# A change to a kernel

A Trainium2 kernel in raw Bass. Each change is traced through the code before it is run; then its result is given, and at the end why.

## The inputs

From the reference program:

~~~python
kernel_name = 'mk_xattn_ffn_d1_seqx_r8_7afb2b'
~~~

The reference program's inputs, by name, type and shape:

~~~text
x: float32 [4, 512, 128]
ctx_1024: float32 [4, 77, 128]
L0_xattn_Wq: float32 [128, 128]
L0_xattn_bq: float32 [128]
L0_xattn_Wk: float32 [128, 128]
L0_xattn_bk: float32 [128]
L0_xattn_Wv: float32 [128, 128]
L0_xattn_bv: float32 [128]
L0_ffn_w1: float32 [8, 512, 128]
L0_ffn_w2: float32 [8, 128, 256]
L0_ffn_router_w: float32 [8, 128]
~~~

## The kernel

This version passes the check below. Parts that the changes do not touch are left out, as marked.

~~~python
import concourse.bass as bass
from concourse import mybir
from contextlib import ExitStack
def xattn_moe_kernel(
    nc: bass.Bass,
    x_rows: bass.AP,
    x_cols: bass.AP,
    first_pack: bass.AP,
    wq_rows: bass.AP,
    later_pack: bass.AP,
    bv_row: bass.AP,
    w1_cols: bass.AP,
    w2_cols: bass.AP,
    out: bass.AP,
):
    fp32 = mybir.dt.float32
    fp32r = mybir.dt.float32r
    bf16 = mybir.dt.bfloat16
    i32 = mybir.dt.int32
    u32 = mybir.dt.uint32
    ALU = mybir.AluOpType
    ACT = mybir.ActivationFunctionType
    AX = mybir.AxisListType
    P = 128
    D = 128
    T = 512
    J = T // P
    B = x_cols.shape[1] // T
    N = B * J
    E = w1_cols.shape[1] // (4 * P)
    F = w2_cols.shape[1] // (E * D) * P
    KEYS = first_pack.shape[1] - D - 2 - E
    XW = D + E
    XV = XW + 1
    SC = KEYS + E
    EPS = 1e-5
    EARLY = 2
    MOST = E * (P - 1)
    NT_ALL = (B * 2 * T + MOST) // P
    NT_EARLY = ((EARLY + 1) * 2 * T + MOST) // P
    NSPARE = NT_ALL - B * 2 * T // P
    AFTER = [EARLY, EARLY + 1, B]
    FULL = [-(-(n * 2 * T - MOST) // P) // 2 * 2 for n in AFTER[:-1]]
    NT = [FULL[0], FULL[1] - FULL[0], NT_ALL - FULL[1]]
    G = len(NT)
    FIRST = [sum(NT[:g]) for g in range(G)]
    NPAIR = [(n + 1) // 2 for n in NT]
    PFIRST = [sum(NPAIR[:g]) for g in range(G)]
    PAIRS = sum(NPAIR)
    NTMAX = max(NT)
    W = D + 1
    CAP = B * T + P
    SPARE_ROW = E * CAP
    ROWS = SPARE_ROW + NSPARE * P
    NOWHERE = float(1 << 20)
    SEG = 2 * E
    def group_of_pair(q):
        return max(g for g in range(G) if q >= PFIRST[g])
    def tiles_of(q):
        g = group_of_pair(q)
        i = q - PFIRST[g]
        return [FIRST[g] + t for t in range(2 * i, min(2 * i + 2, NT[g]))]
    def end_of(q):
        return tiles_of(q)[-1] + 1
    def pair_of(k):
        return next(q for q in range(PAIRS) if k in tiles_of(q))
    NX = 6
    NY = 4
    NSG = 3
    NOB = 10
    W_PACK = 2
    TANH_AT = PFIRST[2] + 2
    EARLY_PAIRS = pair_of(NT_EARLY - 1) + 1
    ctx = ExitStack()
    with ctx, nc.allow_low_precision(reason="sums of whole numbers below 2**24, kept as integers"):
        def sb(name, shape, dt=fp32):
            return ctx.enter_context(nc.sbuf_tensor(name, shape, dt))
        def sem(name):
            return ctx.enter_context(nc.semaphore(name))
        fpack = sb("fpack", [D, KEYS + D + 2 + E])
        wq = sb("wq", [D, D])
        LP = (B - 1) * KEYS + D + 1 + D
# ... lines 83 to 87 left out
        at = (B - 1) * KEYS
# ... lines 89 to 92 left out
        def context(a, z):
            return fpack[:, a:z] if z <= KEYS else lpack[:, a - KEYS:z - KEYS]
# ... lines 95 to 99 left out
        ident = sb("ident", [P, P])
        centre = sb("centre", [P, P])
        ones = sb("ones", [P, P])
        ones_b = sb("ones_b", [P, P], bf16)
        before_f = sb("before_f", [P, P])
        before_b = sb("before_b", [P, P], bf16)
        half_neg = sb("half_neg", [P, J])
        zeros = sb("zeros", [P, NSPARE * W])
        iota_e = sb("iota_e", [P, E])
        iota_t = sb("iota_t", [P, NTMAX])
        iota_row = sb("iota_row", [P, NTMAX])
        under = sb("under", [P, SEG, SEG])
        weight = sb("weight", [P, SEG])
        act_warm = sb("act_warm", [P, 1])
        wq_mean = sb("wq_mean", [D, 1])
        wq_scaled = sb("wq_scaled", [D, D])
        wq_c = sb("wq_c", [D, D])
        bq_rep = sb("bq_rep", [D, P])
        bv_rep = sb("bv_rep", [D, KEYS])
# ... lines 119 to 151 left out
        left = sb("left", [P, G - 1, E])
# ... lines 153 to 160 left out
        n_seg = sb("n_seg", [P, SEG])
        r_seg = sb("r_seg", [P, SEG])
        ahead_p = sb("ahead_p", [P, G, SEG, SEG])
        ahead = sb("ahead", [P, G, SEG])
        end = sb("end", [P, G, SEG])
        off = sb("off", [P, G, SEG + 1])
        gap = sb("gap", [P, G, SEG])
        ge = sb("ge", [P, G, NTMAX, SEG])
        ge_w = sb("ge_w", [P, NTMAX, SEG])
        gap_p = sb("gap_p", [P, G, NTMAX, SEG])
        gap_s = sb("gap_s", [P, G, NTMAX])
        tab_e = sb("tab_e", [P, G * NTMAX], i32)
        tab_r = sb("tab_r", [P, G * NTMAX], i32)
        dist = sb("dist", [P, N, E])
        dist_r = sb("dist_r", [P, N, E])
        tanh_h = sb("tanh_h", [P, N, E])
        den = sb("den", [P, N, E])
        rden = sb("rden", [P, N, E])
        prob = sb("prob", [P, N, E])
# ... lines 180 to 192 left out
        part2 = sb("part2", [P, N, D])
        res = sb("res", [P, B, J, D])
        x_sorted = nc.dram_tensor("x_sorted", (ROWS, W), fp32).ap()
        y_tok = nc.dram_tensor("y_tok", (2 * N * P, D), fp32).ap()
        bank = [ctx.enter_context(nc.psum_tensor(f"bank{i}", [P, T], fp32)) for i in range(8)]
        h_ps, xT_ps, yT_ps, o_ps = bank[0:2], bank[2], bank[3], bank[4]
        k_ps, w_ps, m_ps, cb_ps = bank[0], bank[1], bank[2], bank[3]
        eT_ps, av_ps, v_ps = bank[6], bank[7], bank[7]
        def sc_of(b):
            return bank[(5, 4, 0, 5)[b]]
        def av_of(b, j):
            return av_ps[:, j * XV:(j + 1) * XV] if j < J - 1 else sc_of(b)[:, J * SC:J * SC + XV]
        def v_of(i):
            return v_ps[0:KEYS, 0:2 * XW] if i == 0 else w_ps[0:KEYS, P:P + 2 * XW]
        def pos_of(b):
            return sc_of(b)[:, 0:(J + 1) * E].rearrange("p (j e) -> p j e", e=E)
        s_fpack, s_wq, s_lpack, s_bv = sem("s_fpack"), sem("s_wq"), sem("s_lpack"), sem("s_bv")
        s_rows = [sem(f"s_rows{b}") for b in range(B)]
        s_cols = [sem(f"s_cols{b}") for b in range(B)]
        s_w1 = [sem(f"s_w1_{i}") for i in range(E // W_PACK)]
        s_w2 = sem("s_w2")
# ... lines 214 to 217 left out
        s_under0, s_under, s_pad, s_zeros, s_weight0, s_weight, s_homes = (
            sem("s_under0"), sem("s_under"), sem("s_pad"), sem("s_zeros"), sem("s_weight0"), sem("s_weight"),
            sem("s_homes"))
# ... lines 221 to 224 left out
        s_m_ps, s_m, s_cb_ps, s_cb, s_v_ps, s_v = (
            sem("s_m_ps"), sem("s_m"), sem("s_cb_ps"), sem("s_cb"), sem("s_v_ps"), sem("s_v"))
# ... lines 227 to 231 left out
        s_eT_ps, s_eT, s_av, s_x2 = sem("s_eT_ps"), sem("s_eT"), sem("s_av"), sem("s_x2")
        s_st2, s_mv2, s_veps2, s_rstd2, s_nb2, s_xn_v, s_xn_a = (
            sem("s_st2"), sem("s_mv2"), sem("s_veps2"), sem("s_rstd2"), sem("s_nb2"), sem("s_xn_v"), sem("s_xn_a"))
        s_srt, s_sel, s_pick, s_pos, s_slote, s_row0, s_slotp, s_slots = (
            sem("s_srt"), sem("s_sel"), sem("s_pick"), sem("s_pos"), sem("s_slote"), sem("s_row0"), sem("s_slotp"),
            sem("s_slots"))
        s_full, s_rest, s_fillr, s_rowtab, s_tabe, s_tabr = (
            sem("s_full"), sem("s_rest"), sem("s_fillr"), sem("s_rowtab"), sem("s_tabe"), sem("s_tabr"))
        s_scat = [sem(f"s_scat{b}") for b in range(B)]
        s_dist, s_distr, s_tanh, s_den, s_rden, s_prob, s_psum, s_rpsum, s_comb = (
            sem("s_dist"), sem("s_distr"), sem("s_tanh"), sem("s_den"), sem("s_rden"), sem("s_prob"), sem("s_psum"),
            sem("s_rpsum"), sem("s_comb"))
        s_xt = [sem(f"s_xt{i}") for i in range(NX)]
        s_xT_ps, s_xh, s_xl, s_h, s_sg, s_y = (
            sem("s_xT_ps"), sem("s_xh"), sem("s_xl"), sem("s_h"), sem("s_sg"), sem("s_y"))
        s_yT_ps, s_yT, s_o, s_ob = sem("s_yT_ps"), sem("s_yT"), sem("s_o"), sem("s_ob")
# ... lines 248 to 251 left out
        def loaded(q):
            return 16 * sum(len(tiles_of(p)) for p in range(q % NX, q + 1, NX))
        def back(q_end, i):
            return 16 * sum(len(tiles_of(q)) for q in range(q_end) if q % NOB == i)
        block = ctx.enter_context(nc.Block())
        KEY_PARTS = [(0, KEYS), (KEYS, B * KEYS)]
        def bcast(ap, n):
            return ap.unsqueeze(2).to_broadcast([ap.shape[0], ap.shape[1], n])
        def load_results(eng, b, q_end):
# ... lines 261 to 266 left out
        def _(sp):
            def load_rows(b):
                sp.dma_start(x[:, b * J:(b + 1) * J, 0:D],
                             x_rows[:, b * J * D:(b + 1) * J * D].rearrange("p (j d) -> p j d", d=D)
                             ).then_inc(s_rows[b], 16)
            def load_cols(b):
                sp.dma_start(xT[:, b, :], x_cols[:, b * T:(b + 1) * T]).then_inc(s_cols[b], 16)
            def load_w1(i):
                n = W_PACK * 2 * F
                sp.dma_start(w1_raw[:, i * W_PACK:(i + 1) * W_PACK, :].rearrange("p e f -> p (e f)"),
                             w1_cols[:, i * n:(i + 1) * n]).then_inc(s_w1[i], 16)
            def fill_spare():
                sp.wait_ge(s_zeros, 1)
                sp.dma_start(x_sorted[SPARE_ROW:ROWS, :].rearrange("(p n) d -> p (n d)", n=NSPARE), zeros[:]
                             ).then_inc(s_spare, 16)
            def fill_pads(first, n):
                sp.wait_ge(s_fillr, 1)
                for e in range(first, first + n):
                    row = sp.value_load(fill_r[0:1, e:e + 1], min_val=0, max_val=ROWS - P)
                    sp.dma_start(x_sorted[bass.ds(row, P), :], zeros[:, 0:W]).then_inc(s_pads, 16)
            def load_pair(q):
                g = group_of_pair(q)
                if q >= NX:
                    sp.wait_ge(s_xT_ps, q - NX + 1)
                    sp.wait_ge(s_home, q - NX + 1)
                for i, k in enumerate(tiles_of(q)):
                    slot = g * NTMAX + k - FIRST[g]
                    row = sp.value_load(tab_r[0:1, slot:slot + 1], min_val=0, max_val=ROWS - P)
                    sp.dma_start(xt[:, q % NX, i, :], x_sorted[bass.ds(row, P), :]).then_inc(s_xt[q % NX], 16)
            def store_out(b):
                sp.wait_ge(s_res, J * (b + 1))
                sp.dma_start(out[:, b * J * D:(b + 1) * J * D],
                             res[:, b, :, :].rearrange("p j d -> p (j d)")).then_inc(s_out, 16)
            sp.dma_start(fpack[:], first_pack).then_inc(s_fpack, 16)
            sp.dma_start(wq[:], wq_rows).then_inc(s_wq, 16)
            load_rows(0)
            load_cols(0)
            sp.dma_start(lpack[:, 0:LP], later_pack).then_inc(s_lpack, 16)
            sp.dma_start(vb[:, 0:D], bv_row.to_broadcast([KEYS, D])).then_inc(s_bv, 16)
            load_rows(1)
            load_cols(1)
# ... lines 308 to 314 left out
            load_w1(3)
            sp.dma_start(w2[:], w2_cols).then_inc(s_w2, 16)
            fill_spare()
            for g in range(G):
                if g == G - 1:
                    sp.wait_ge(s_spare, 16)
                    sp.wait_ge(s_pads, 16 * E)
                sp.wait_ge(s_tabr, g + 1)
                for b in range(AFTER[g] - (EARLY if g == 0 else 1), AFTER[g]):
                    sp.wait_ge(s_scat[b], 16 * 2 * J)
                for q in range(PFIRST[g], PFIRST[g] + NPAIR[g]):
                    load_pair(q)
                    if g == 1:
                        fill_pads(E - NPAIR[1] + q - PFIRST[1], 1)
# ... lines 329 to 332 left out
            for b in range(B):
                store_out(b)
            sp.wait_ge(s_out, 16 * B)
        @block.gpsimd
        def _(pool):
            nc.gpsimd.memset(ident[:], 0.0).then_inc(s_ident0, 1)
            nc.gpsimd.memset(half_neg[:], -0.5).then_inc(s_half, 1)
            nc.gpsimd.memset(before_f[:], 1.0).then_inc(s_before0, 1)
            pool.wait_ge(s_ident0, 1)
            nc.gpsimd.affine_select(out=ident[:], in_=ident[:], compare_op=ALU.not_equal, fill=1.0, base=0,
                                    pattern=[[-1, P]], channel_multiplier=1).then_inc(s_ident, 1)
            pool.wait_ge(s_before0, 1)
            nc.gpsimd.affine_select(out=before_f[:], in_=before_f[:], compare_op=ALU.is_gt, fill=0.0, base=0,
                                    pattern=[[1, P]], channel_multiplier=-1).then_inc(s_before1, 1)
            nc.gpsimd.memset(v[:, :, XW:XV], 1.0).then_inc(s_vones, 1)
            nc.gpsimd.memset(under[:], 1.0).then_inc(s_under0, 1)
            nc.gpsimd.memset(ones_b[:], 1.0).then_inc(s_onesb, 1)
            nc.gpsimd.memset(pick[:], 0.0).then_inc(s_pad, 1)
            nc.gpsimd.memset(zeros[:], 0.0).then_inc(s_zeros, 1)
            nc.gpsimd.memset(weight[:], 1.0).then_inc(s_weight0, 1)
            pool.wait_ge(s_under0, 1)
            nc.gpsimd.affine_select(out=under[:], in_=under[:], compare_op=ALU.is_gt, fill=0.0, base=0,
                                    pattern=[[1, SEG], [-1, SEG]], channel_multiplier=0).then_inc(s_under, 1)
            pool.wait_ge(s_weight0, 1)
            nc.gpsimd.memset(weight[:].rearrange("p (h e) -> p h e", e=E)[:, :, E - 1:E], 1.0 - E
                             ).then_inc(s_weight, 1)
            nc.gpsimd.iota(iota_e[:], pattern=[[1, E]], base=0, channel_multiplier=0,
                           allow_small_or_imprecise_dtypes=True)
            nc.gpsimd.iota(row0[:, 0, :], pattern=[[CAP, E]], base=0, channel_multiplier=0,
                           allow_small_or_imprecise_dtypes=True)
            nc.gpsimd.iota(row0_127[:], pattern=[[CAP, E]], base=1 - P, channel_multiplier=0,
                           allow_small_or_imprecise_dtypes=True)
            nc.gpsimd.iota(iota_t[:], pattern=[[1, NTMAX]], base=0, channel_multiplier=0,
                           allow_small_or_imprecise_dtypes=True)
            nc.gpsimd.iota(iota_row[:], pattern=[[P, NTMAX]], base=0, channel_multiplier=0,
                           allow_small_or_imprecise_dtypes=True).then_inc(s_iota, 1)
            nc.gpsimd.iota(xn2[:, :, :, D].rearrange("p (b j) c -> p b j c", j=J),
                           pattern=[[2 * J * P, B], [P, J], [J * P, 2]], base=-int(NOWHERE), channel_multiplier=1,
                           allow_small_or_imprecise_dtypes=True).then_inc(s_homes, 1)
            def first_norm(b):
                r = slice(b * J, (b + 1) * J)
                pool.wait_ge(s_mv, J * (b + 1))
                nc.gpsimd.tensor_scalar(veps[:, r], mv[:, r, 1], EPS, None, ALU.add).then_inc(s_veps, 1)
                pool.wait_ge(s_half, 1)
                pool.wait_ge(s_veps, b + 1)
                nc.gpsimd.tensor_tensor(rstd[:, r], veps[:, r], half_neg[:], ALU.pow).then_inc(s_rstd, 1)
            def second_norm(b):
                r = slice(b * J, (b + 1) * J)
                pool.wait_ge(s_mv2, J * (b + 1))
                nc.gpsimd.tensor_scalar(veps2[:, r], mv2[:, r, 1], EPS, None, ALU.add).then_inc(s_veps2, 1)
                pool.wait_ge(s_veps2, b + 1)
                nc.gpsimd.tensor_tensor(rstd2[:, r], veps2[:, r], half_neg[:], ALU.pow).then_inc(s_rstd2, 1)
            def scatter(b, c):
                pool.wait_ge(s_homes, 1)
                pool.wait_ge(s_slots, b + 1)
                for j in range(J):
# ... lines 389 to 393 left out
                    nc.gpsimd.indirect_dma_start(
                        out=x_sorted, out_offset=bass.IndirectOffsetOnAxis(ap=slots[:, b, i:i + 1], axis=0),
                        in_=xn2[:, b * J + j, c, :], in_offset=None,
                        bounds_check=ROWS - 1).then_inc(s_scat[b], 16)
            def send_back(q):
                pool.wait_ge(s_ob, q + 1)
# ... lines 400 to 428 left out
            def move_k(i):
                a, z = KEY_PARTS[i]
                act.wait_ge(s_k_ps, i + 1)
                nc.scalar.activation(kT[:, a:z], k_ps[:, a:z], ACT.Identity, bias=bk).then_inc(s_k, 1)
# ... lines 433 to 438 left out
            def move_cb(i):
                a, z = KEY_PARTS[i]
                act.wait_ge(s_cb_ps, i + 1)
                nc.scalar.activation(cbias[:, a:z], cb_ps[:, a:z], ACT.Copy).then_inc(s_cb, 1)
# ... lines 443 to 453 left out
            def move_eT(b):
                act.wait_ge(s_eT_ps, b + 1)
                nc.scalar.activation(eT[:, b, :], eT_ps[0:KEYS, :], ACT.Copy).then_inc(s_eT, 1)
            def round_w1(e):
                act.wait_ge(s_w1[e // W_PACK], 16)
                at = e * 4 * F
                nc.scalar.activation(w1[:, at:at + 2 * F], w1_raw[:, e, :], ACT.Copy).then_inc(s_w1hi, 1)
# ... lines 461 to 466 left out
            def router_tanh():
                act.wait_ge(s_distr, 1)
                nc.scalar.activation(tanh_h[:], dist_r[:], ACT.Tanh, scale=0.5).then_inc(s_tanh, 1)
# ... lines 470 to 539 left out
        def _(dve):
# ... lines 541 to 559 left out
            def move_wr():
                dve.wait_ge(s_wr_ps, 1)
                nc.vector.tensor_copy(m[:, :, KEYS:SC], w_ps[:, 0:E].unsqueeze(1).to_broadcast([D, B, E])
                                      ).then_inc(s_wr, 1)
            def rep_bv():
                dve.wait_ge(s_lpack, 16)
                nc.vector.tensor_scalar(bv_rep[:], ones[:, 0:KEYS], bv_col, None, ALU.mult).then_inc(s_bvrep, 1)
            def move_u():
                dve.wait_ge(s_u_ps, 2)
                nc.vector.tensor_copy(u_cols, w_ps[:, E:2 * E]).then_inc(s_u, 1)
                nc.vector.tensor_copy(vb[:, D:XW], w_ps[0:KEYS, 2 * E:3 * E]).then_inc(s_bvw, 1)
# ... lines 571 to 586 left out
            def score_max(b):
                dve.wait_ge(s_score, b + 1)
                r = slice(b * J, (b + 1) * J)
                nc.vector.tensor_reduce(nmax[:, r], attn[:, r, :], AX.X, ALU.max, negate=True).then_inc(s_nmax, 1)
            def attend(b):
                dve.wait_ge(s_av, b + 1)
                n = b * J
                sums = av_ps[:, 0:(J - 1) * XV].rearrange("p (j v) -> p j v", v=XV)[:, :, XW:XV]
                nc.vector.reciprocal(rsum[:, n:n + J - 1].unsqueeze(2), sums).then_inc(s_rsum, 1)
                nc.vector.reciprocal(rsum[:, n + J - 1:n + J], av_of(b, J - 1)[:, XW:XV]).then_inc(s_rsum, 1)
                dve.wait_ge(s_rsum, 2 * (b + 1))
                dve.wait_ge(s_xw, b + 1)
                dve.wait_ge(s_rows[b], 16)
                for j in range(J):
                    nc.vector.scalar_tensor_tensor(
                        out=x2[:, n + j, :], in0=av_of(b, j)[:, 0:XW], scalar=rsum[:, n + j:n + j + 1],
                        in1=x[:, n + j, :], op0=ALU.mult, op1=ALU.add).then_inc(s_x2, 1)
# ... lines 604 to 625 left out
            def norm_bias(b):
                r = slice(b * J, (b + 1) * J)
                dve.wait_ge(s_rstd2, b + 1)
                nc.vector.scalar_tensor_tensor(out=nbias2[:, r], in0=mv2[:, r, 0], scalar=-1.0, in1=rstd2[:, r],
                                               op0=ALU.mult, op1=ALU.mult).then_inc(s_nb2, 1)
            def normalise(b):
                dve.wait_ge(s_rstd2, b + 1)
                for n in range(b * J, (b + 1) * J):
                    nc.vector.tensor_scalar(xn2[:, n, :, 0:D], x2[:, n, 0:D].unsqueeze(1).to_broadcast([P, 2, D]), mv2[:, n, 0:1], rstd2[:, n:n + 1],
                                            ALU.subtract, ALU.mult).then_inc(s_xn_v, 1)
            def place(b):
                dve.wait_ge(s_pos, b + 1)
                dve.wait_ge(s_iota, 1)
                if b >= 1:
                    dve.wait_ge(s_row0, b)
                nc.vector.tensor_tensor(slot_e[:, b, :, :], pos_of(b)[:, 0:J, :],
                                        row0[:, b, :].unsqueeze(1).to_broadcast([P, J, E]), ALU.add).then_inc(s_slote, 1)
                nc.vector.tensor_tensor(row0[:, b + 1, :], pos_of(b)[:, J, :], row0[:, b, :], ALU.add
                                        ).then_inc(s_row0, 1)
                dve.wait_ge(s_slote, b + 1)
                nc.vector.tensor_tensor(slot_p[:, b, :, :, :], pick[:, b, :, 0:J, :],
                                        slot_e[:, b, :, :].unsqueeze(1).to_broadcast([P, 2, J, E]),
                                        ALU.mult).then_inc(s_slotp, 1)
                dve.wait_ge(s_slotp, b + 1)
                nc.vector.tensor_reduce(slots[:, b, :].rearrange("p (c j) -> p c j", c=2), slot_p[:, b, :, :, :],
                                        AX.X, ALU.add).then_inc(s_slots, 1)
            def tile_rows(g, n_of, r_of, m):
                n = NT[g]
                done = 9 * g
                dve.wait_ge(s_under, 1)
                nc.vector.tensor_tensor(ahead_p[:, g, 0:m, 0:m], n_of.unsqueeze(1).to_broadcast([P, m, m]),
                                        under[:, 0:m, 0:m], ALU.mult).then_inc(s_rowtab, 1)
                dve.wait_ge(s_rowtab, done + 1)
                nc.vector.tensor_reduce(ahead[:, g, 0:m], ahead_p[:, g, 0:m, 0:m], AX.X, ALU.add).then_inc(s_rowtab, 1)
                dve.wait_ge(s_rowtab, done + 2)
                nc.vector.tensor_tensor(end[:, g, 0:m], ahead[:, g, 0:m], n_of, ALU.add).then_inc(s_rowtab, 1)
                nc.vector.scalar_tensor_tensor(out=off[:, g, 0:m], in0=ahead[:, g, 0:m], scalar=-float(P), in1=r_of,
                                               op0=ALU.mult, op1=ALU.add).then_inc(s_rowtab, 1)
                dve.wait_ge(s_rowtab, done + 4)
                nc.vector.tensor_scalar(off[:, g, m:m + 1], end[:, g, m - 1:m], -float(P), float(SPARE_ROW), ALU.mult,
                                        ALU.add).then_inc(s_rowtab, 1)
                nc.vector.tensor_tensor(ge[:, g, 0:n, 0:m], bcast(iota_t[:, 0:n], m),
                                        end[:, g, 0:m].unsqueeze(1).to_broadcast([P, n, m]), ALU.is_ge
                                        ).then_inc(s_rowtab, 1)
                dve.wait_ge(s_rowtab, done + 5)
                nc.vector.tensor_tensor(gap[:, g, 0:m], off[:, g, 1:m + 1], off[:, g, 0:m], ALU.subtract
                                        ).then_inc(s_rowtab, 1)
                dve.wait_ge(s_rowtab, done + 7)
                nc.vector.tensor_tensor(gap_p[:, g, 0:n, 0:m], ge[:, g, 0:n, 0:m],
                                        gap[:, g, 0:m].unsqueeze(1).to_broadcast([P, n, m]), ALU.mult
                                        ).then_inc(s_rowtab, 1)
                dve.wait_ge(s_rowtab, done + 8)
                nc.vector.tensor_reduce(gap_s[:, g, 0:n], gap_p[:, g, 0:n, 0:m], AX.X, ALU.add).then_inc(s_rowtab, 1)
                dve.wait_ge(s_rowtab, done + 9)
                nc.vector.scalar_tensor_tensor(out=tab_r[:, g * NTMAX:g * NTMAX + n], in0=gap_s[:, g, 0:n],
                                               scalar=off[:, g, 0:1], in1=iota_row[:, 0:n], op0=ALU.add, op1=ALU.add
                                               ).then_inc(s_tabr, 1)
            def full_tiles(g):
                done = 4 * g
                dve.wait_ge(s_row0, AFTER[g])
                nc.vector.tensor_tensor(cnt_i[:, g, :], row0[:, AFTER[g], :], row0[:, 0, :], ALU.subtract
                                        ).then_inc(s_full, 1)
                dve.wait_ge(s_full, done + 1)
                nc.vector.tensor_scalar(full[:, g, :], cnt_i[:, g, :], 7, None, ALU.logical_shift_right
                                        ).then_inc(s_full, 1)
                dve.wait_ge(s_full, done + 2)
                n_of, r_of = full[:, 0, :], row0[:, 0, :]
                if g >= 1:
                    nc.vector.tensor_tensor(n_full[:], full[:, g, :], taken[:, g - 1, :], ALU.subtract
                                            ).then_inc(s_full, 1)
                    nc.vector.scalar_tensor_tensor(out=r_full[:], in0=taken[:, g - 1, :], scalar=float(P),
                                                   in1=row0[:, 0, :], op0=ALU.mult, op1=ALU.add).then_inc(s_full, 1)
                    done = done + 2
                    dve.wait_ge(s_full, done + 2)
                    n_of, r_of = n_full[:], r_full[:]
                tile_rows(g, n_of, r_of, E)
                n = NT[g]
                nc.vector.tensor_reduce(tab_e[:, g * NTMAX:g * NTMAX + n], ge[:, g, 0:n, 0:E], AX.X, ALU.add
                                        ).then_inc(s_tabe, 1)
                nc.vector.tensor_scalar(left[:, g, :], ahead[:, g, 0:E], -1.0, float(n), ALU.mult, ALU.add
                                        ).then_inc(s_full, 1)
                dve.wait_ge(s_full, done + 3)
                if g == 0:
                    nc.vector.scalar_tensor_tensor(out=taken[:, 0, :], in0=left[:, 0, :], scalar=0.0, in1=n_of,
                                                   op0=ALU.max, op1=ALU.min).then_inc(s_full, 1)
                    done = done - 1
                else:
                    nc.vector.tensor_scalar(cnt_up[:], cnt_i[:, g, :], float(P - 1), None, ALU.add).then_inc(s_full, 1)
                    nc.vector.scalar_tensor_tensor(out=new[:, g, :], in0=left[:, g, :], scalar=0.0, in1=n_of,
                                                   op0=ALU.max, op1=ALU.min).then_inc(s_full, 1)
                    dve.wait_ge(s_full, done + 5)
                    nc.vector.tensor_tensor(taken[:, g, :], new[:, g, :], taken[:, g - 1, :], ALU.add
                                            ).then_inc(s_full, 1)
                    done = done + 1
                dve.wait_ge(s_full, done + 5)
            def fill_rows():
                dve.wait_ge(s_row0, B)
                nc.vector.tensor_copy(fill_r[:], row0[:, B, :]).then_inc(s_fillr, 1)
            def rest_sizes():
                dve.wait_ge(s_row0, B)
                nc.vector.tensor_tensor(all_up[:], row0[:, B, :], row0_127[:], ALU.subtract).then_inc(s_rest, 1)
                nc.vector.tensor_scalar(til[:], cnt_up[:], 7, None, ALU.logical_shift_right).then_inc(s_rest, 1)
                dve.wait_ge(s_rest, 2)
                nc.vector.tensor_scalar(til_all[:], all_up[:], 7, None, ALU.logical_shift_right).then_inc(s_rest, 1)
                nc.vector.tensor_tensor(low[:], til[:], taken[:, G - 2, :], ALU.max).then_inc(s_rest, 1)
                dve.wait_ge(s_rest, 4)
                nc.vector.tensor_tensor(n_seg[:, 0:E], low[:], taken[:, G - 2, :], ALU.subtract).then_inc(s_rest, 1)
                nc.vector.tensor_tensor(n_seg[:, E:SEG], til_all[:], low[:], ALU.subtract).then_inc(s_rest, 1)
                nc.vector.scalar_tensor_tensor(out=r_seg[:, 0:E], in0=taken[:, G - 2, :], scalar=float(P),
                                               in1=row0[:, 0, :], op0=ALU.mult, op1=ALU.add).then_inc(s_rest, 1)
                nc.vector.scalar_tensor_tensor(out=r_seg[:, E:SEG], in0=low[:], scalar=float(P), in1=row0[:, 0, :],
                                               op0=ALU.mult, op1=ALU.add).then_inc(s_rest, 1)
            def rest_rows():
                dve.wait_ge(s_rest, 8)
                tile_rows(G - 1, n_seg[:], r_seg[:], SEG)
            def rest_experts():
                n = NT[G - 1]
                at = (G - 1) * NTMAX
                dve.wait_ge(s_rowtab, 9 * G)
                dve.wait_ge(s_weight, 1)
                nc.vector.tensor_tensor(ge_w[:], ge[:, G - 1, :, :], weight[:].unsqueeze(1).to_broadcast([P, n, SEG]),
                                        ALU.mult).then_inc(s_rest, 1)
                dve.wait_ge(s_rest, 9)
                nc.vector.tensor_reduce(tab_e[:, at:at + n], ge_w[:], AX.X, ALU.add).then_inc(s_tabe, 1)
            def split_w1(e):
                dve.wait_ge(s_w1[e // W_PACK], 16)
                dve.wait_ge(s_w1hi, e + 1)
                at = e * 4 * F
                nc.vector.tensor_tensor(w1[:, at + 2 * F:at + 4 * F], w1_raw[:, e, :],
                                        w1[:, at:at + 2 * F].bitcast(fp32), ALU.subtract).then_inc(s_w1lo, 1)
            def weigh_a():
                dve.wait_ge(s_srt, N)
                dve.wait_ge(s_rstd2, B)
                nc.vector.tensor_tensor(dist[:], srt[:], srt[:, :, 0:1].to_broadcast([P, N, E]), ALU.subtract
                                        ).then_inc(s_dist, 1)
                dve.wait_ge(s_dist, 1)
                nc.vector.tensor_tensor(dist_r[:], dist[:], bcast(rstd2[:], E), ALU.mult).then_inc(s_distr, 1)
            def weigh_b():
                dve.wait_ge(s_tanh, 1)
                nc.vector.tensor_scalar(den[:], tanh_h[:], -1.0, 1.0, ALU.mult, ALU.add).then_inc(s_den, 1)
                dve.wait_ge(s_den, 1)
                nc.vector.reciprocal(rden[:], den[:]).then_inc(s_rden, 1)
                dve.wait_ge(s_rden, 1)
                nc.vector.scalar_tensor_tensor(out=prob[:], in0=tanh_h[:], scalar=1.0, in1=rden[:], op0=ALU.add,
                                               op1=ALU.mult).then_inc(s_prob, 1)
                dve.wait_ge(s_prob, 1)
                nc.vector.tensor_reduce(psum_e[:], prob[:], AX.X, ALU.add).then_inc(s_psum, 1)
                dve.wait_ge(s_psum, 1)
                nc.vector.reciprocal(rpsum[:], psum_e[:]).then_inc(s_rpsum, 1)
                dve.wait_ge(s_rpsum, 1)
                nc.vector.tensor_tensor(comb[:], prob[:, :, 0:2], bcast(rpsum[:], 2), ALU.mult).then_inc(s_comb, 1)
            def add_first(b):
                dve.wait_ge(s_ga[b], 16)
# ... lines 779 to 797 left out
            def split_x(q):
                dve.wait_ge(s_xh, q + 1)
                if q >= 2:
                    dve.wait_ge(s_h, end_of(q - 2))
                n = len(tiles_of(q))
                nc.vector.tensor_tensor(xlT[:, q % 2, 0:n, :], xT_ps[:, 0:n * P].rearrange("p (n t) -> p n t", n=n),
                                        xhT[:, q % 2, 0:n, :].bitcast(fp32), ALU.subtract).then_inc(s_xl, 1)
# ... lines 805 to 817 left out
            def find_homes(q):
                t = tiles_of(q)
                n = len(t)
                dve.wait_ge(s_xt[q % NX], loaded(q))
                nc.vector.tensor_scalar(home[:, t[0]:t[0] + n], xt[:, q % NX, 0:n, D], NOWHERE, None, ALU.add
                                        ).then_inc(s_home, 1)
# ... lines 824 to 853 left out
            select(2)
            scores(3)
            score_max(3)
            place(2)
            full_tiles(0)
            split_w1(2)
            norm_bias(2)
            split_w1(3)
            attend(3)
            second_stats(3)
            select(3)
            split_w1(4)
            split_w1(5)
            place(3)
            fill_rows()
            split_w1(6)
            split_w1(7)
            norm_bias(3)
            full_tiles(1)
            split_x(0)
            find_homes(0)
            for q in range(PAIRS + 2):
                if q < PAIRS:
                    for k in tiles_of(q):
                        multiply(k)
                if q + 1 < PAIRS:
                    split_x(q + 1)
                    find_homes(q + 1)
                if q >= 2:
                    move_o(q - 2)
                if q == 0:
                    rest_sizes()
                if q == 1:
                    rest_rows()
                if q == 2:
                    rest_experts()
                if q == TANH_AT - 1:
                    weigh_a()
                if q == TANH_AT + 1:
                    weigh_b()
            combine(0)
            for b in range(1, B):
                combine_scaled(b)
        @block.tensor
        def _(pe):
            def project_keys(i):
                a, z = KEY_PARTS[i]
                if i >= 1:
                    pe.wait_ge(s_k, i)
                nc.tensor.matmul(k_ps[:, a:z], wkT, context(a, z), start=True, stop=True).then_inc(s_k_ps, 1)
            def fold_query(i):
                a, z = KEY_PARTS[i]
                pe.wait_ge(s_k, i + 1)
                if i >= 1:
                    pe.wait_ge(s_m, i)
                nc.tensor.matmul(m_ps[:, a:z], wq_c[:], kT[:, a:z], start=True, stop=True).then_inc(s_m_ps, 1)
                pe.wait_ge(s_bqrep, 1)
                if i >= 1:
                    pe.wait_ge(s_cb, i)
                nc.tensor.matmul(cb_ps[:, a:z], bq_rep[:], kT[:, a:z], start=True, stop=True).then_inc(s_cb_ps, 1)
            def centre_router():
                pe.wait_ge(s_centre, 1)
                nc.tensor.matmul(w_ps[:, 0:E], centre[:], wrT, start=True, stop=True).then_inc(s_wr_ps, 1)
            def route_values():
                pe.wait_ge(s_wr, 1)
                nc.tensor.matmul(w_ps[:, E:2 * E], wv_rows, wr_c, start=True, stop=True).then_inc(s_u_ps, 1)
                pe.wait_ge(s_bvrep, 1)
                nc.tensor.matmul(w_ps[0:KEYS, 2 * E:3 * E], bv_rep[:], wr_c, start=True, stop=True).then_inc(s_u_ps, 1)
# ... lines 922 to 942 left out
            def transpose_attn(b):
                if b >= 1:
                    pe.wait_ge(s_eT, b)
                for j in range(J):
                    pe.wait_ge(s_exp, b * J + j + 1)
                    last = nc.tensor.transpose(eT_ps[0:KEYS, j * P:(j + 1) * P], attn[:, b * J + j, :], ident[:])
                last.then_inc(s_eT_ps, 1)
            def weigh_values(b):
                pe.wait_ge(s_v, b // 2 + 1)
                pe.wait_ge(s_vones, 1)
                pe.wait_ge(s_eT, b + 1)
                pe.wait_ge(s_xw, b + 1)
                if b >= 1:
                    pe.wait_ge(s_x2, J * b)
                for j in range(J):
                    last = nc.tensor.matmul(av_of(b, j), eT[:, b, j * P:(j + 1) * P], v[:, b, :], start=True, stop=True)
                last.then_inc(s_av, 1)
            def count(b):
                pos = pos_of(b)
                pe.wait_ge(s_pick, b + 1)
                pe.wait_ge(s_before, 1)
                pe.wait_ge(s_onesb, 1)
                for c in range(2):
                    nc.tensor.matmul(pos, before_b[:], pick[:, b, c, :, :], start=c == 0, stop=False)
                for j in range(J):
                    for c in range(2):
                        last = nc.tensor.matmul(pos[:, j + 1:J + 1, :], ones_b[:],
                                                pick[:, b, c, j:j + 1, :].to_broadcast([P, J - j, E]), start=False,
                                                stop=j == J - 1 and c == 1)
                last.then_inc(s_pos, 1)
# ... lines 973 to 979 left out
            def expand(q, k, expert):
# ... lines 981 to 990 left out
                pe.wait_ge(s_xl, q + 1)
                nc.tensor.matmul(o, low, w_high, start=False, stop=True).then_inc(s_h, 1)
            def transpose_y(q):
                if q >= 1:
                    pe.wait_ge(s_yT, q)
                for i, k in enumerate(tiles_of(q)):
                    pe.wait_ge(s_y, k + 1)
                    for c in range(2):
                        at = i * F + c * P
                        last = nc.tensor.transpose(yT_ps[:, at:at + P], y[:, k % NY, c * P:(c + 1) * P], ident[:])
                last.then_inc(s_yT_ps, 1)
            def contract(q, experts):
                pe.wait_ge(s_yT, q + 1)
                if q >= 1:
                    pe.wait_ge(s_ob, q)
                for i, k in enumerate(tiles_of(q)):
                    for c in range(2):
                        last = nc.tensor.matmul(o_ps[:, i * D:(i + 1) * D], yT[:, q % 2, i, c * P:(c + 1) * P],
                                                w2[:, bass.ds(experts[k] * (2 * D) + c * D, D)],
                                                start=c == 0, stop=c == 1)
                last.then_inc(s_o, 1)
            pe.wait_ge(s_fpack, 16)
            project_keys(0)
            centre_router()
            pe.wait_ge(s_wqc, 1)
            fold_query(0)
            score(0)
            pe.wait_ge(s_lpack, 16)
# ... lines 1019 to 1030 left out
            count(0)
            transpose_attn(2)
            score(3)
            count(1)
            weigh_values(2)
            count(2)
            transpose_attn(3)
            weigh_values(3)
            count(3)
            experts = {}
            def load_experts(q):
                g = group_of_pair(q)
                pe.wait_ge(s_tabe, g + 1)
                for k in tiles_of(q):
                    slot = g * NTMAX + k - FIRST[g]
                    experts[k] = pe.value_load(tab_e[0:1, slot:slot + 1], min_val=0, max_val=E - 1)
            load_experts(0)
            pe.wait_ge(s_slote, B)
            pe.wait_ge(s_row0, B)
            pe.wait_ge(s_x2, B * J)
            pe.wait_ge(s_w1lo, E)
            pe.wait_ge(s_w2, 16)
# ... lines 1053 to 1058 left out
                if q + 1 < PAIRS:
                    transpose_rows(q + 1)
                if 1 <= q <= PAIRS:
                    transpose_y(q - 1)
                if q >= 2:
                    contract(q - 2, experts)
def kernel(**inputs):
    import numpy as np
    import concourse.bacc as bacc
    from concourse.bass_utils import run_bass_kernel_spmd
    x = np.asarray(inputs["x"])
    context = np.asarray(inputs["ctx_1024"])
    B, T, D = x.shape
    w1 = np.asarray(inputs["L0_ffn_w1"])
    w2 = np.asarray(inputs["L0_ffn_w2"])
    E = w1.shape[0]
    P = 128
    wv = np.asarray(inputs["L0_xattn_Wv"])
    bv = np.asarray(inputs["L0_xattn_bv"])
    tokens = x.reshape(B * T, D)
    arrays = {
        "x_rows": tokens.reshape(B * T // P, P, D).transpose(1, 0, 2).reshape(P, -1),
        "x_cols": tokens.T,
        "first_pack": np.concatenate([context[0].T, np.asarray(inputs["L0_xattn_Wk"]).T,
                                      np.asarray(inputs["L0_xattn_bk"])[:, None],
                                      np.asarray(inputs["L0_xattn_bq"])[:, None],
                                      np.asarray(inputs["L0_ffn_router_w"]).T], axis=1),
        "wq_rows": np.asarray(inputs["L0_xattn_Wq"]),
        "later_pack": np.concatenate([context[1:].reshape(-1, D).T, wv, bv[:, None], wv.T], axis=1),
        "bv_row": bv[None, :],
        "w1_cols": w1.transpose(2, 0, 1).reshape(D, -1),
        "w2_cols": w2.reshape(E, D, 2, P).transpose(3, 0, 2, 1).reshape(P, -1),
    }
    arrays = {name: np.ascontiguousarray(a) for name, a in arrays.items()}
    nc = bacc.Bacc("TRN2", target_bir_lowering=False, num_devices=1)
    args = {name: nc.dram_tensor(name, a.shape, mybir.dt.from_np(a.dtype), kind="ExternalInput").ap()
            for name, a in arrays.items()}
    out = nc.dram_tensor("out", (P, B * T // P * D), mybir.dt.float32, kind="ExternalOutput").ap()
    xattn_moe_kernel(nc, out=out, **args)
    r = run_bass_kernel_spmd(nc, [arrays], core_ids=[0])
    tokens_out = r.results[0]["out"].reshape(P, B * T // P, D).transpose(1, 0, 2)
    return np.ascontiguousarray(tokens_out).reshape(B, T, D)
~~~

## The check

Each version is built for the chip and then run in the instruction-level simulator with its race detector on. The run must end, and the outputs must be finite and agree with the reference within bounds. A version can fail by a data race, a semaphore race, a deadlock, NaN or inf, wrong values, a read of memory that it has not written, or a refusal by the build. The simulator fills memory that was never written with NaN and refuses most reads of bytes that still belong to an earlier tile.

## Change 1, to the kernel above

~~~diff
--- before.py
+++ after.py
@@ -69,6 +69,7 @@
     NSG = 3
     NOB = 10
     W_PACK = 2
+    TABLES_AT = 2
     TANH_AT = PFIRST[2] + 2
     EARLY_PAIRS = pair_of(NT_EARLY - 1) + 1
     ctx = ExitStack()
@@ -106,10 +107,10 @@
         half_neg = sb("half_neg", [P, J])
         zeros = sb("zeros", [P, NSPARE * W])
         iota_e = sb("iota_e", [P, E])
-        iota_t = sb("iota_t", [P, NTMAX])
-        iota_row = sb("iota_row", [P, NTMAX])
+        tile_no = sb("tile_no", [P, 1])
+        tile_row = sb("tile_row", [P, 1])
         under = sb("under", [P, SEG, SEG])
-        weight = sb("weight", [P, SEG])
+        jumps = sb("jumps", [P, G, 2, SEG])
         act_warm = sb("act_warm", [P, 1])
         wq_mean = sb("wq_mean", [D, 1])
         wq_scaled = sb("wq_scaled", [D, D])
@@ -164,13 +165,10 @@
         ahead = sb("ahead", [P, G, SEG])
         end = sb("end", [P, G, SEG])
         off = sb("off", [P, G, SEG + 1])
-        gap = sb("gap", [P, G, SEG])
-        ge = sb("ge", [P, G, NTMAX, SEG])
-        ge_w = sb("ge_w", [P, NTMAX, SEG])
-        gap_p = sb("gap_p", [P, G, NTMAX, SEG])
-        gap_s = sb("gap_s", [P, G, NTMAX])
-        tab_e = sb("tab_e", [P, G * NTMAX], i32)
-        tab_r = sb("tab_r", [P, G * NTMAX], i32)
+        behind = sb("behind", [P, G, 2, SEG])
+        sums = sb("sums", [P, G, 2])
+        row_col = sb("row_col", [P, G])
+        tab = sb("tab", [1, G, 2, NTMAX], i32)
         dist = sb("dist", [P, N, E])
         dist_r = sb("dist_r", [P, N, E])
         tanh_h = sb("tanh_h", [P, N, E])
@@ -196,6 +194,7 @@
         y_tok = nc.dram_tensor("y_tok", (2 * N * P, D), fp32).ap()
         bank = [ctx.enter_context(nc.psum_tensor(f"bank{i}", [P, T], fp32)) for i in range(8)]
         h_ps, xT_ps, yT_ps, o_ps = bank[0:2], bank[2], bank[3], bank[4]
+        tab_ps = bank[4][0:1, T - 2 * NTMAX:T]
         k_ps, w_ps, m_ps, cb_ps = bank[0], bank[1], bank[2], bank[3]
         eT_ps, av_ps, v_ps = bank[6], bank[7], bank[7]
         def sc_of(b):
@@ -235,8 +234,8 @@
         s_srt, s_sel, s_pick, s_pos, s_slote, s_row0, s_slotp, s_slots = (
             sem("s_srt"), sem("s_sel"), sem("s_pick"), sem("s_pos"), sem("s_slote"), sem("s_row0"), sem("s_slotp"),
             sem("s_slots"))
-        s_full, s_rest, s_fillr, s_rowtab, s_tabe, s_tabr = (
-            sem("s_full"), sem("s_rest"), sem("s_fillr"), sem("s_rowtab"), sem("s_tabe"), sem("s_tabr"))
+        s_full, s_rest, s_fillr, s_rowtab, s_tab_ps, s_tab = (
+            sem("s_full"), sem("s_rest"), sem("s_fillr"), sem("s_rowtab"), sem("s_tab_ps"), sem("s_tab"))
         s_scat = [sem(f"s_scat{b}") for b in range(B)]
         s_dist, s_distr, s_tanh, s_den, s_rden, s_prob, s_psum, s_rpsum, s_comb = (
             sem("s_dist"), sem("s_distr"), sem("s_tanh"), sem("s_den"), sem("s_rden"), sem("s_prob"), sem("s_psum"),
@@ -290,8 +289,8 @@
                     sp.wait_ge(s_xT_ps, q - NX + 1)
                     sp.wait_ge(s_home, q - NX + 1)
                 for i, k in enumerate(tiles_of(q)):
-                    slot = g * NTMAX + k - FIRST[g]
-                    row = sp.value_load(tab_r[0:1, slot:slot + 1], min_val=0, max_val=ROWS - P)
+                    slot = k - FIRST[g]
+                    row = sp.value_load(tab[0:1, g, 0, slot:slot + 1], min_val=0, max_val=ROWS - P)
                     sp.dma_start(xt[:, q % NX, i, :], x_sorted[bass.ds(row, P), :]).then_inc(s_xt[q % NX], 16)
             def store_out(b):
                 sp.wait_ge(s_res, J * (b + 1))
@@ -319,7 +318,7 @@
                 if g == G - 1:
                     sp.wait_ge(s_spare, 16)
                     sp.wait_ge(s_pads, 16 * E)
-                sp.wait_ge(s_tabr, g + 1)
+                sp.wait_ge(s_tab, g + 1)
                 for b in range(AFTER[g] - (EARLY if g == 0 else 1), AFTER[g]):
                     sp.wait_ge(s_scat[b], 16 * 2 * J)
                 for q in range(PFIRST[g], PFIRST[g] + NPAIR[g]):
@@ -349,12 +348,12 @@
             nc.gpsimd.memset(ones_b[:], 1.0).then_inc(s_onesb, 1)
             nc.gpsimd.memset(pick[:], 0.0).then_inc(s_pad, 1)
             nc.gpsimd.memset(zeros[:], 0.0).then_inc(s_zeros, 1)
-            nc.gpsimd.memset(weight[:], 1.0).then_inc(s_weight0, 1)
+            nc.gpsimd.memset(jumps[:], 1.0).then_inc(s_weight0, 1)
             pool.wait_ge(s_under0, 1)
             nc.gpsimd.affine_select(out=under[:], in_=under[:], compare_op=ALU.is_gt, fill=0.0, base=0,
                                     pattern=[[1, SEG], [-1, SEG]], channel_multiplier=0).then_inc(s_under, 1)
             pool.wait_ge(s_weight0, 1)
-            nc.gpsimd.memset(weight[:].rearrange("p (h e) -> p h e", e=E)[:, :, E - 1:E], 1.0 - E
+            nc.gpsimd.memset(jumps[:, G - 1, 1, :].rearrange("p (h e) -> p h e", e=E)[:, :, E - 1:E], 1.0 - E
                              ).then_inc(s_weight, 1)
             nc.gpsimd.iota(iota_e[:], pattern=[[1, E]], base=0, channel_multiplier=0,
                            allow_small_or_imprecise_dtypes=True)
@@ -362,9 +361,9 @@
                            allow_small_or_imprecise_dtypes=True)
             nc.gpsimd.iota(row0_127[:], pattern=[[CAP, E]], base=1 - P, channel_multiplier=0,
                            allow_small_or_imprecise_dtypes=True)
-            nc.gpsimd.iota(iota_t[:], pattern=[[1, NTMAX]], base=0, channel_multiplier=0,
+            nc.gpsimd.iota(tile_no[:], pattern=[[0, 1]], base=0, channel_multiplier=1,
                            allow_small_or_imprecise_dtypes=True)
-            nc.gpsimd.iota(iota_row[:], pattern=[[P, NTMAX]], base=0, channel_multiplier=0,
+            nc.gpsimd.iota(tile_row[:], pattern=[[0, 1]], base=0, channel_multiplier=P,
                            allow_small_or_imprecise_dtypes=True).then_inc(s_iota, 1)
             nc.gpsimd.iota(xn2[:, :, :, D].rearrange("p (b j) c -> p b j c", j=J),
                            pattern=[[2 * J * P, B], [P, J], [J * P, 2]], base=-int(NOWHERE), channel_multiplier=1,
@@ -650,7 +649,6 @@
                 nc.vector.tensor_reduce(slots[:, b, :].rearrange("p (c j) -> p c j", c=2), slot_p[:, b, :, :, :],
                                         AX.X, ALU.add).then_inc(s_slots, 1)
             def tile_rows(g, n_of, r_of, m):
-                n = NT[g]
                 done = 9 * g
                 dve.wait_ge(s_under, 1)
                 nc.vector.tensor_tensor(ahead_p[:, g, 0:m, 0:m], n_of.unsqueeze(1).to_broadcast([P, m, m]),
@@ -664,22 +662,25 @@
                 dve.wait_ge(s_rowtab, done + 4)
                 nc.vector.tensor_scalar(off[:, g, m:m + 1], end[:, g, m - 1:m], -float(P), float(SPARE_ROW), ALU.mult,
                                         ALU.add).then_inc(s_rowtab, 1)
-                nc.vector.tensor_tensor(ge[:, g, 0:n, 0:m], bcast(iota_t[:, 0:n], m),
-                                        end[:, g, 0:m].unsqueeze(1).to_broadcast([P, n, m]), ALU.is_ge
+                dve.wait_ge(s_rowtab, done + 5)
+                dve.wait_ge(s_weight, 1)
+                nc.vector.tensor_tensor(jumps[:, g, 0, 0:m], off[:, g, 1:m + 1], off[:, g, 0:m], ALU.subtract
                                         ).then_inc(s_rowtab, 1)
-                dve.wait_ge(s_rowtab, done + 5)
-                nc.vector.tensor_tensor(gap[:, g, 0:m], off[:, g, 1:m + 1], off[:, g, 0:m], ALU.subtract
-                                        ).then_inc(s_rowtab, 1)
+                dve.wait_ge(s_rowtab, done + 6)
+                nc.vector.scalar_tensor_tensor(out=behind[:, g, :, 0:m],
+                                               in0=end[:, g, 0:m].unsqueeze(1).to_broadcast([P, 2, m]),
+                                               scalar=tile_no[:], in1=jumps[:, g, :, 0:m], op0=ALU.is_le,
+                                               op1=ALU.mult).then_inc(s_rowtab, 1)
                 dve.wait_ge(s_rowtab, done + 7)
-                nc.vector.tensor_tensor(gap_p[:, g, 0:n, 0:m], ge[:, g, 0:n, 0:m],
-                                        gap[:, g, 0:m].unsqueeze(1).to_broadcast([P, n, m]), ALU.mult
-                                        ).then_inc(s_rowtab, 1)
+                nc.vector.tensor_reduce(sums[:, g, :], behind[:, g, :, 0:m], AX.X, ALU.add).then_inc(s_rowtab, 1)
                 dve.wait_ge(s_rowtab, done + 8)
-                nc.vector.tensor_reduce(gap_s[:, g, 0:n], gap_p[:, g, 0:n, 0:m], AX.X, ALU.add).then_inc(s_rowtab, 1)
-                dve.wait_ge(s_rowtab, done + 9)
-                nc.vector.scalar_tensor_tensor(out=tab_r[:, g * NTMAX:g * NTMAX + n], in0=gap_s[:, g, 0:n],
-                                               scalar=off[:, g, 0:1], in1=iota_row[:, 0:n], op0=ALU.add, op1=ALU.add
-                                               ).then_inc(s_tabr, 1)
+                nc.vector.scalar_tensor_tensor(out=row_col[:, g:g + 1], in0=sums[:, g, 0:1], scalar=off[:, g, 0:1],
+                                               in1=tile_row[:], op0=ALU.add, op1=ALU.add).then_inc(s_rowtab, 1)
+            def move_tables(g):
+                n = NT[g]
+                dve.wait_ge(s_tab_ps, g + 1)
+                nc.vector.tensor_copy(tab[:, g, :, 0:n], tab_ps[:, 0:2 * n].rearrange("p (c n) -> p c n", c=2)
+                                      ).then_inc(s_tab, 1)
             def full_tiles(g):
                 done = 4 * g
                 dve.wait_ge(s_row0, AFTER[g])
@@ -699,10 +700,7 @@
                     dve.wait_ge(s_full, done + 2)
                     n_of, r_of = n_full[:], r_full[:]
                 tile_rows(g, n_of, r_of, E)
-                n = NT[g]
-                nc.vector.tensor_reduce(tab_e[:, g * NTMAX:g * NTMAX + n], ge[:, g, 0:n, 0:E], AX.X, ALU.add
-                                        ).then_inc(s_tabe, 1)
-                nc.vector.tensor_scalar(left[:, g, :], ahead[:, g, 0:E], -1.0, float(n), ALU.mult, ALU.add
+                nc.vector.tensor_scalar(left[:, g, :], ahead[:, g, 0:E], -1.0, float(NT[g]), ALU.mult, ALU.add
                                         ).then_inc(s_full, 1)
                 dve.wait_ge(s_full, done + 3)
                 if g == 0:
@@ -738,15 +736,6 @@
             def rest_rows():
                 dve.wait_ge(s_rest, 8)
                 tile_rows(G - 1, n_seg[:], r_seg[:], SEG)
-            def rest_experts():
-                n = NT[G - 1]
-                at = (G - 1) * NTMAX
-                dve.wait_ge(s_rowtab, 9 * G)
-                dve.wait_ge(s_weight, 1)
-                nc.vector.tensor_tensor(ge_w[:], ge[:, G - 1, :, :], weight[:].unsqueeze(1).to_broadcast([P, n, SEG]),
-                                        ALU.mult).then_inc(s_rest, 1)
-                dve.wait_ge(s_rest, 9)
-                nc.vector.tensor_reduce(tab_e[:, at:at + n], ge_w[:], AX.X, ALU.add).then_inc(s_tabe, 1)
             def split_w1(e):
                 dve.wait_ge(s_w1[e // W_PACK], 16)
                 dve.wait_ge(s_w1hi, e + 1)
@@ -857,6 +846,7 @@
             place(2)
             full_tiles(0)
             split_w1(2)
+            move_tables(0)
             norm_bias(2)
             split_w1(3)
             attend(3)
@@ -872,6 +862,7 @@
             full_tiles(1)
             split_x(0)
             find_homes(0)
+            move_tables(1)
             for q in range(PAIRS + 2):
                 if q < PAIRS:
                     for k in tiles_of(q):
@@ -885,8 +876,8 @@
                     rest_sizes()
                 if q == 1:
                     rest_rows()
-                if q == 2:
-                    rest_experts()
+                if q == TABLES_AT + 1:
+                    move_tables(G - 1)
                 if q == TANH_AT - 1:
                     weigh_a()
                 if q == TANH_AT + 1:
@@ -1009,6 +1000,13 @@
                                                 w2[:, bass.ds(experts[k] * (2 * D) + c * D, D)],
                                                 start=c == 0, stop=c == 1)
                 last.then_inc(s_o, 1)
+            def transpose_tables(g):
+                n = NT[g]
+                pe.wait_ge(s_rowtab, 9 * (g + 1))
+                if g >= 1:
+                    pe.wait_ge(s_tab, g)
+                nc.tensor.transpose(tab_ps[:, 0:n], row_col[0:n, g:g + 1], ident[0:n, 0:n])
+                nc.tensor.transpose(tab_ps[:, n:2 * n], sums[0:n, g, 1:2], ident[0:n, 0:n]).then_inc(s_tab_ps, 1)
             pe.wait_ge(s_fpack, 16)
             project_keys(0)
             centre_router()
@@ -1034,16 +1032,18 @@
             count(1)
             weigh_values(2)
             count(2)
+            transpose_tables(0)
             transpose_attn(3)
             weigh_values(3)
             count(3)
+            transpose_tables(1)
             experts = {}
             def load_experts(q):
                 g = group_of_pair(q)
-                pe.wait_ge(s_tabe, g + 1)
+                pe.wait_ge(s_tab, g + 1)
                 for k in tiles_of(q):
-                    slot = g * NTMAX + k - FIRST[g]
-                    experts[k] = pe.value_load(tab_e[0:1, slot:slot + 1], min_val=0, max_val=E - 1)
+                    slot = k - FIRST[g]
+                    experts[k] = pe.value_load(tab[0:1, g, 1, slot:slot + 1], min_val=0, max_val=E - 1)
             load_experts(0)
             pe.wait_ge(s_slote, B)
             pe.wait_ge(s_row0, B)
@@ -1062,6 +1062,8 @@
                     transpose_y(q - 1)
                 if q >= 2:
                     contract(q - 2, experts)
+                if q == TABLES_AT:
+                    transpose_tables(G - 1)
 def kernel(**inputs):
     import numpy as np
     import concourse.bacc as bacc
~~~

### Trace

1. The diff in order.
   - `TABLES_AT = 2` is added.
   - `iota_t`, `iota_row`, `weight` become `tile_no`, `tile_row` [P,1] and `jumps` [P,G,2,SEG].
   - `gap`, `ge`, `ge_w`, `gap_p`, `gap_s`, `tab_e`, `tab_r` become `behind`, `sums`, `row_col` and `tab` [1,G,2,NTMAX] i32.
   - `tab_ps` is the last 2*NTMAX columns of partition 0 in bank 4.
   - `s_tabe`, `s_tabr` become `s_tab_ps`, `s_tab`.
   - SP reads `tab[0:1, g, 0, slot]` after `s_tab`.
   - Pool fills `jumps` and makes the two iotas per partition.
   - `tile_rows` is rewritten, `move_tables` is added, and `rest_experts` and the `tab_e` reduce go.
   - DVE calls `move_tables(0)`, `(1)` and `(G-1)`, the last at q=3.
   - PE gains `transpose_tables(g)` after count(2), after count(3), and at q=2 after contract(0). `load_experts` reads row 1 of `tab`.

2. Sizes. The w1 loads end at index 3 with W_PACK 2, so E=8. With B=4 and T=512, MOST=1016 and NT_ALL=5112//128=39. FULL=[8,16], NT=[8,8,23], NTMAX=23, NPAIR=[4,4,12], PFIRST=[0,4,8], PAIRS=20. `tab_ps` covers columns 466..511, and group 2 uses 46 of them, which fits. Each n is at most 128, so one table entry per partition fits.

3. `s_rowtab` count: ahead_p 1, ahead 2, end 3, off 4, last off 5, jumps 6, behind 7, sums 8, row_col 9. PE waits 9, 18 and 27. The next group's first inner wait is 9g+1, and all increments come from DVE in program order. `jumps` reads `off` after done+5, `behind` reads after done+6, `sums` after done+7, `row_col` after done+8. The count holds.

4. Are the values the same? `end is_le tile_no` on partition t equals the old `t >= end`. Row 0 sums the gaps; adding off[0] and P*t gives the old row. Row 1 for g=0,1 sums ones, the old expert count. For g=2 the entries at 7 and 15 are 1-E=-7, as in `weight`. Column 0 of g=2 is written by DVE, column 1 by Pool, and the `s_weight` wait precedes. The fp32 transpose moves whole numbers below 2**24, and the copy casts to i32. Values agree.

5. Are the operands legal and written? Input [n,1] with identity [n,n] gives [1,n] at partition 0. DVE reads PSUM into SBUF with only one PSUM input. The scalar `tile_no[:]` is [P,1] fp32. `s_iota` sits on a later iota than `tile_no`, and is waited in `place`; each Pool core handles its own partitions in order. `ident` was already used by transpose_attn. `tab` is written for slots 0..n-1 and read in that range. Memory shrinks. These points close.

6. Can it deadlock at group 0? PE waits rowtab 9. DVE reaches it after place(2), which needs count(2), already issued, and score(3), issued earlier. move_tables(0) comes later on DVE, after split_w1(2). If ACT's w1 rounding sits behind eT(3), PE has by then been released by full_tiles(0). No cycle.

7. Group 1: PE waits 18 after count(3). DVE needs place(3), fed by count(3), then full_tiles(1). DVE's split_x(0) needs rows transposed after transpose_tables(1), and rowtab 18 precedes split_x(0). Group 2: rowtab 27 comes at DVE q=1, needing only PE work of q<=1 and transpose_rows(2), also issued at q=1. No cycle. SP waits for `s_tab` 3 before pair 8, while move_tables(2) comes at DVE q=3. That closes.

8. Accumulation bits in bank 4: does a transpose clear an open group? count(1) is complete before transpose_tables(0) in PE order. contract(0) stops both its groups before transpose_tables(2), and contract(1) starts new ones. No group is broken.

9. Who else uses bank 4 beside the first two tables? `sc_of(1)` is bank 4. DVE reads of it, scores(1), attend(1) and place(1), precede rowtab 9. After transpose_tables(0), PE writes banks 6, 7 and 5 until transpose_tables(1), which waits `s_tab` 1. move_tables(1) precedes multiply(0) on DVE, and contract(0) depends on multiply(0) through `s_y` and `s_yT`. Ordered. ACT readers of bank 4, if any, are in omitted lines.

10. Group 2 against `move_o`. At PE q=2, contract(0) writes `o_ps`=bank 4 and increments `s_o` to 1. DVE's move_o(0), at its q=2, is the evacuation of `o_ps`. PE next runs transpose_tables(2), waiting `s_rowtab` 27 and `s_tab` 2. Which of these follows move_o(0)? Rowtab 27 is made at DVE q=1, before move_o(0); `s_tab` 2 is made before the loop. Neither carries `s_ob` 1. So PE may write bank 4, quadrant 0, while DVE reads columns 0..255 of the same bank and partition. The bytes are disjoint, but the Trainium skill's PSUM page says a different address in one bank and quadrant still collides, and asks for ordering by bank.

11. Does the existing code order such disjoint-column pairs? `project_keys(1)` waits `s_k` 1 before writing other columns of `k_ps`, and `fold_query(1)` waits `s_m` 1 and `s_cb` 1 likewise. Those waits serve the bank, not the bytes. contract(q) waits `s_ob` q. The new transpose into the same bank has no such wait.

12. The reader side: DVE at q=3 does move_o(1), then move_tables(2). contract(2), at PE q=4, waits `s_ob` 2 and `s_yT` 3. `s_ob` 2 appears with move_o(1), ahead of move_tables(2). transpose_y(3) needs multiply(7), and expand(4) visibly needs split_x(4), both earlier on DVE. Printed lines give no edge from `s_tab` 3 to contract(2), as load_experts for group 2 concerns pair 8. So contract(2) can write bank 4 under the read of `tab_ps`. In time the gap may be comfortable here; in step 10 the transpose follows contract(0) directly.

13. Weighing: values, counts, first writes and deadlock all close. Two bank 4 pairs stay open, the earlier being transpose_tables(2) against move_o(0), then move_tables(2) against contract(2). The forecast is a PSUM bank conflict, at transpose_tables(2) first. The remaining doubt is whether overlap is required in time, and whether omitted bodies add an edge.

Verdict before the run: it fails with a data race (chance of passing: 36 in 100).

### Result

The version failed with a data race.

~~~text
PsumBankConflict: PSUM bank conflict (core 0): DVE READ(bank4) and the earlier PE WRITE(bank4) both use PSUM bank 4, partitions 0-31, and nothing orders them: the earlier instruction is PE instruction #145 and engine DVE is only synchronized with PE instructions through #143.
Prior Instruction I-2757 :  PE Matmult out=[dt.float32@bank4_set+489:[[512, 1], [1, 23]]] in=[dt.float32@ident_set:[[128, 23], [1, 23]], dt.float32@sums_set+5:[[6, 23], [1, 1]]] start_tensor_calc=True stop_tensor_calc=True is_transpose=True tile_size=(32, 32) tile_position=(0, 0)  update:S[s_tab_ps]++1
Current Instruction I-2028 : DVE TensorCopy wait:S[s_o]>=1 out=[dt.float32@ob_set:[[2560, 128], [1, 256]]] in=[dt.float32@bank4_set:[[512, 128], [1, 256]]]  update:S[s_ob]++1
~~~

## Trying a fix

Step 10: PE #145, `sums` into bank 4 column 489, is `transpose_tables(2)`; DVE's `s_o>=1` copy is `move_o(0)`, synchronized only through #143. PE must await `s_ob` 1 there. Step 12's pair needs `s_tab` 3 before `contract(2)`.

~~~diff
--- before.py
+++ after.py
@@ -995,4 +995,6 @@
                 if q >= 1:
                     pe.wait_ge(s_ob, q)
+                if q == TABLES_AT:
+                    pe.wait_ge(s_tab, G)
                 for i, k in enumerate(tiles_of(q)):
                     for c in range(2):
@@ -1006,4 +1008,6 @@
                 if g >= 1:
                     pe.wait_ge(s_tab, g)
+                if g == G - 1:
+                    pe.wait_ge(s_ob, TABLES_AT - 1)
                 nc.tensor.transpose(tab_ps[:, 0:n], row_col[0:n, g:g + 1], ident[0:n, 0:n])
                 nc.tensor.transpose(tab_ps[:, n:2 * n], sums[0:n, g, 1:2], ident[0:n, 0:n]).then_inc(s_tab_ps, 1)
~~~

`s_ob` 1 follows the read of `move_o(0)`, and `s_tab` 3 follows the read of `move_tables(2)`, so both bank 4 pairs are ordered. The new risk is deadlock: `move_o(0)` needs PE work already issued at q=2, and `move_tables(2)` at DVE q=3 needs nothing from `contract(2)`. No cycle shows in the printed lines. Omitted PE and ACT lines, and values the first fault hid, leave a small doubt. Chance of passing: 89 in 100.

The patched version passed the check.

The run confirms that both waits together order bank 4 without deadlock or wrong values; the patched version was not run on a chip. The `s_ob` wait cures the reported pair. The `s_tab` wait for step 12's pair was not tested alone, so its need is not proven. The tables stay in bank 4; PE gives up running `transpose_tables(2)` beside `move_o(0)` and `contract(2)` beside `move_tables(2)`.

## Why change 1 failed

The deciding rule is order by bank and quadrant, not by bytes; the checker's message and the Trainium skill's PSUM page both state it. In the first kernel `contract(q)` waited for `s_ob` q, and no printed loop line put another bank 4 writer beside it.

A chip could be harmed: by that page an actual overlap raises `PSUM_COLLISION` and mostly gives the reader wrong data. Whether these short transposes overlap the copy in time was not run.

The trace in hindsight. The forecast was right, by the real cause. Step 10 decided it. The recount gives `NT` [8, 8, 23], `PAIRS` 20, nine `s_rowtab` increments per group and first column 466, as the trace has them.

The result settles step 13's doubt whether overlap in time is required: a missing order suffices for the checker. The second pair, step 12's `move_tables(2)` against `contract(2)`, was not reported, as the run stopped at the first. The patched version orders it with the wait for `s_tab` 3, and no run had that pair without the wait once the first was cured. Steps 9 and 12 lean partly on left-out bodies, and step 9 says so for ACT readers of bank 4.

To carry over. When a small result is placed in spare columns of a PSUM bank already in rotation, check the new write against every other engine's read or write of that bank and quadrant, and the rotation's next access by another engine against the new read; disjoint columns order nothing.
